# A change to a kernel

A Trainium2 kernel in raw Bass. Each change is traced through the code before it is run; then its result is given, and at the end why.

## The inputs

From the reference program:

~~~python
kernel_name = 'mk_perceiver_d4_seqx_r8_5e0c7f'
~~~

The reference program's inputs, by name, type and shape:

~~~text
x: float32 [128, 32, 128]
ctx_2048: float32 [128, 257, 256]
mask_BxS2_if0: int32 [128, 257]
L0_xattn_W_in: float32 [128, 128]
L0_xattn_b_in: float32 [128]
L0_xattn_g_res: float32 [128]
L0_xattn_g_init: float32 [256]
L0_attn_Wq: float32 [128, 128]
L0_attn_Wk: float32 [128, 32]
L0_attn_Wv: float32 [128, 32]
L0_attn_Wo: float32 [128, 128]
L0_ffn_w_q: float32 [128, 2048]
L0_ffn_bn_gamma: float32 [2048]
L0_ffn_bn_beta: float32 [2048]
L0_ffn_keys: float32 [8, 32, 2, 128]
L0_ffn_down_embed: float32 [1024, 128]
L0_ffn_up_embed: float32 [1024, 128]
L1_xattn_w_qkv: float32 [384, 128]
L1_xattn_w_proj: float32 [128, 128]
L1_xattn_b_proj: float32 [128]
L1_attn_W_in: float32 [128, 512]
L1_attn_conv_w: float32 [256, 1, 4]
L1_attn_W_x: float32 [256, 32]
L1_attn_W_dt: float32 [16, 256]
L1_attn_b_dt: float32 [256]
L1_attn_W_Bp: float32 [16, 256]
L1_attn_D_param: float32 [256]
L1_attn_W_out: float32 [256, 128]
L1_ffn_W_fc: float32 [512, 128]
L1_ffn_ln_w: float32 [512]
L1_ffn_ln_b: float32 [512]
L1_ffn_W_proj: float32 [128, 512]
L2_xattn_Wq: float32 [128, 1024]
L2_xattn_Wkv: float32 [256, 2048]
L2_xattn_null_kv: float32 [2, 64]
L2_xattn_Wout: float32 [1024, 128]
L2_xattn_ln_scale: float32 [128]
L2_xattn_ln_bias: float32 [128]
L2_attn_Wq: float32 [128, 128]
L2_attn_bq: float32 [128]
L2_attn_Wk: float32 [128, 128]
L2_attn_bk: float32 [128]
L2_attn_Wv: float32 [128, 128]
L2_attn_bv: float32 [128]
L2_attn_temperature: float32 [16, 1, 1]
L2_ffn_w1: float32 [512, 128]
L2_ffn_b1: float32 [512]
L2_ffn_w2: float32 [128, 512]
L2_ffn_b2: float32 [128]
L3_xattn_W_in: float32 [128, 128]
L3_xattn_b_in: float32 [128]
L3_xattn_g_res: float32 [128]
L3_xattn_g_init: float32 [256]
L3_attn_Wf: float32 [128, 1, 1]
L3_attn_Wi: float32 [128, 1, 1]
L3_attn_Wh: float32 [128, 1, 1]
L3_ffn_W_lin: float32 [128, 128]
L3_ffn_b_lin: float32 [128]
L3_ffn_gate_w: float32 [8, 128]
L3_ffn_left: float32 [8, 128, 4]
L3_ffn_right: float32 [8, 4, 128]
~~~

## The kernel

This version passes the check below. Parts that the changes do not touch are left out, as marked.

~~~python
from contextlib import ExitStack
import concourse.bass as bass
import numpy as np
from concourse import mybir
F32 = mybir.dt.float32
BF16 = mybir.dt.bfloat16
I32 = mybir.dt.int32
U32 = mybir.dt.uint32
ALU = mybir.AluOpType
ACT = mybir.ActivationFunctionType
X = mybir.AxisListType.X
XY = mybir.AxisListType.XY
# ... lines 13 to 18 left out
HEADS = 16
# ... lines 20 to 50 left out
class Core:
    def __init__(self, nc, dram, ctx):
# ... lines 53 to 58 left out
        self.eps = ctx.enter_context(nc.sbuf_tensor("eps", [P, 1], F32))
        self.half = ctx.enter_context(nc.sbuf_tensor("minus_half", [P, 1], F32))
        self.psum = ctx.enter_context(nc.psum_tensor("psum", [P, 8, 512], F32))
# ... lines 62 to 71 left out
class Front:
    def __init__(self, core, stage, name, S, bank, transposed=True, rms=False, pack=1):
        nc = core.nc
        self.core, self.nc, self.S, self.bank, self.rms, self.pack = core, nc, S, bank, rms, pack
# ... lines 76 to 84 left out
    def dve_moments(self, dve, n, only=None):
# ... lines 86 to 91 left out
    def pool_rstd(self, pool, n, only=None):
# ... lines 93 to 97 left out
        eps, half = spread_s(self.core.eps), spread_s(self.core.half)
# ... lines 99 to 106 left out
        self.nc.gpsimd.tensor_tensor(self.rstd[:, lo:hi, :], column(0), half, ALU.pow).then_inc(self.rstd_done, count)
    def dve_normalise(self, dve, n, only=None):
# ... lines 109 to 112 left out
    def pe_transpose(self, pe, n, only=None):
# ... lines 114 to 117 left out
    def act_copy(self, act, n, only=None):
# ... lines 119 to 133 left out
def start(core):
    nc, dram = core.nc, core.dram
    LOADS = 4
    with ExitStack() as st:
# ... lines 138 to 173 left out
        def _(pool):
            pool.wait_ge(const_in, 16)
            nc.gpsimd.memset(core.ones[:, :], 1.0)
            nc.gpsimd.memset(core.half[:, :], -0.5)
# ... lines 178 to 250 left out
def depool_cross(core, name):
    nc, dram = core.nc, core.dram
    S, PACK = 8, 4
    with ExitStack() as st:
# ... lines 255 to 317 left out
        def _(pe):
            pe.sem_inc(out_done, U)
            pe.sem_inc(added, U)
# ... lines 321 to 337 left out
def rotary_attention(core, name):
    nc, dram = core.nc, core.dram
    S = 4
    with ExitStack() as st:
# ... lines 342 to 351 left out
        prob = sb("prob", [P, S, HEADS, SEQ])
# ... lines 353 to 377 left out
        def _(pool):
            nc.gpsimd.memset(vbd[:, :, :, :], 0.0).then_inc(zeroed, 1)
            def step(it, more):
# ... lines 381 to 387 left out
                for s in range(S):
                    pool.wait_ge(summed, n + s + 1)
                    nc.gpsimd.tensor_tensor(prob[:, s, :, :], prob[:, s, :, :], per_row(total[:, s, :]),
# ... lines 391 to 396 left out
        def _(act):
            with act.Fori(0, TILES // S) as it:
# ... lines 399 to 404 left out
                for s in range(S):
                    act.wait_ge(shifted, n + s + 1)
                    nc.scalar.activation(prob[:, s, :, :], prob[:, s, :, :], ACT.Exp).then_inc(exped, 1)
# ... lines 408 to 415 left out
        def _(dve):
            def step(it, more):
# ... lines 418 to 428 left out
                for streams in ((0, 1), (2, 3)):
                    for s in streams:
                        dve.wait_ge(scored, n + s + 1)
                        nc.vector.tensor_tensor(prob[:, s, :, :], bank_b(s).rearrange("p (a w) -> p a w", w=SEQ), band,
                                                ALU.add)
                    dve.drain()
                    for s in streams:
                        nc.vector.tensor_reduce(top[:, s, :], prob[:, s, :, :], X, ALU.max)
                    dve.drain()
                    for s in streams:
                        nc.vector.tensor_tensor(prob[:, s, :, :], prob[:, s, :, :], per_row(top[:, s, :]),
                                                ALU.subtract).then_inc(shifted, 1)
                for streams in ((0, 1), (2, 3)):
                    for s in streams:
                        dve.wait_ge(exped, n + s + 1)
                        nc.vector.tensor_reduce(total[:, s, :], prob[:, s, :, :], X, ALU.add)
                    dve.drain()
                    for s in streams:
                        nc.vector.reciprocal(total[:, s, :], total[:, s, :]).then_inc(summed, 1)
                if more:
                    front.dve_moments(dve, n + S)
                    front.dve_normalise(dve, n + S)
                for s in range(S):
                    dve.wait_ge(out_done, n + s + 1)
                    add_to_x(core, n + s, bank_a(s)[:, 0:D]).then_inc(added, 1)
            front.dve_moments(dve, 0)
            front.dve_normalise(dve, 0)
            over_steps(dve, TILES // S, step)
        @block.tensor
        def _(pe):
            pe.wait_ge(w_in, 48)
            pe.sem_inc(mixed, S)
            pe.sem_inc(added, S)
            pe.sem_inc(vbd_in, 256)
            with pe.Fori(0, TILES // S) as it:
                n = it * S
                pe.wait_ge(added, n + S)
                front.pe_transpose(pe, n)
                for s in range(S):
                    pe.wait_ge(front.xnT_done, n + s + 1)
                    for f in range(4):
                        nc.tensor.matmul(bank_b(s)[:, f * P:(f + 1) * P], w_qk[:, f, :], front.xnT[:, s, :],
                                         start=True, stop=True)
                    nc.tensor.matmul(bank_a(s)[:, 0:G * 8], front.xnT[:, s, :], w_v[:, :], start=True,
                                     stop=True).then_inc(projected, 1)
                for s in range(S):
                    pe.wait_ge(masked, n + s + 1)
                    for b in range(BT):
                        last = nc.tensor.matmul(bank_b(s)[:, b * P:(b + 1) * P],
                                                q4[:, s, b, :, :].rearrange("p j w -> p (j w)"),
                                                kbd[:, s, b, :, :].rearrange("p j w -> p (j w)"), start=True, stop=True)
                    last.then_inc(scored, 1)
                for s in range(S):
                    pe.wait_ge(normal, n + s + 1)
                    for b in range(BT):
                        last = nc.tensor.transpose(bank_a(s)[:, b * P:(b + 1) * P],
                                                   prob[:, s, b * G:(b + 1) * G, :].rearrange("p g k -> p (g k)"),
                                                   core.c("ident"))
                    last.then_inc(turned, 1)
                pe.wait_ge(vbd_in, (it + 2) * 256)
                for s in range(S):
                    pe.wait_ge(probT_done, n + s + 1)
                    for b in range(BT):
                        last = nc.tensor.matmul(bank_b(s)[0:G * 8, b * P:(b + 1) * P], vbd[:, s, b, :], probT[:, s, b, :],
                                                start=True, stop=True)
                    last.then_inc(mixed, 1)
                for s in range(S):
                    pe.wait_ge(mixT_done, n + s + 1)
                    for h in range(G):
                        last = nc.tensor.matmul(bank_a(s)[:, 0:D], mixT[:, s, h, :], w_o[:, h, :], start=(h == 0),
                                                stop=(h == G - 1))
                    last.then_inc(out_done, 1)
def product_key_experts(core, name):
    nc, dram = core.nc, core.dram
    H, K, TOP, KG = 8, 32, 8, 16
    E = K * K
    with ExitStack() as outer:
        keep = lambda n, shape, dt=F32: outer.enter_context(nc.sbuf_tensor(f"{name}_{n}", shape, dt))
        w_sim = keep("w_sim", [D, KG * K])
        b_sim = keep("b_sim", [P, KG * K])
        down = keep("down", [D, E])
        up = keep("up", [P, E // P, D])
        experts_in = core.sem(f"{name}_experts_in")
        query_keys(core, name, w_sim, b_sim, down, up, experts_in)
        S, RING = 2, 4
        sb = keep
        sims = sb("sims", [P, S, KG, K])
        top = sb("top", [P, S, KG, TOP])
        pairs = sb("pairs", [P, H, TOP * TOP])
        best = sb("best", [P, S, H, TOP])
        shift = sb("shift", [P, H, TOP])
        total = sb("total", [P, S, H])
        share = sb("share", [P, RING, P])
        bias = sb("bias", [P, S, H])
        sums = sb("sums", [P, RING, K, K])
        prob = sb("prob", [P, RING, E])
        weight = sb("weight", [P, E])
        value = sb("value", [P, S, E])
# ... lines 527 to 532 stand in the diff
             "simmed", "sims_ready", "valued", "gelued", "cut", "exped", "inverted", "shared", "biased", "summed", "probs", "used",
             "kept", "mixed", "out_done"))
        block = outer.enter_context(nc.Block())
        def over_tiles(eng, phase):
            phase(0, 0, False, True)
            with eng.Fori(0, TILES // 2 - 1) as it:
                phase(1 + 2 * it, 1, True, True)
                phase(2 + 2 * it, 0, True, True)
            phase(TILES - 1, 1, True, False)
        @block.gpsimd
        def _(pool):
            def phase(t, s, before, after):
# ... lines 545 to 551 stand in the diff
                    if after and h == 0:
                        front.pool_rstd(pool, t + s, only=1 - s)
            front.pool_rstd(pool, 0, only=0)
            over_tiles(pool, phase)
        @block.scalar
        def _(act):
            def shift_exp(t):
                act.wait_ge(cut, t + 1)
                nc.scalar.activation(shift[:, :, :], shift[:, :, :], ACT.Exp).then_inc(exped, 1)
            def gelu(t, s):
                act.wait_ge(valued, t + 1)
                nc.scalar.activation(value[:, s, :], pair(2 * s), ACT.Gelu_apprx_tanh).then_inc(gelued, 1)
            def phase(t, s, before, after):
# ... lines 565 to 574 stand in the diff
                                         scale=total[:, s, h:h + 1]).then_inc(shared, 1)
                    if after and h == 2:
                        front.act_copy(act, t + s, only=1 - s)
                if after:
                    shift_exp(t + 1)
                    gelu(t + 1, 1 - s)
            front.act_copy(act, 0, only=0)
            shift_exp(0)
            gelu(0, 0)
            over_tiles(act, phase)
        @block.vector
        def _(dve):
            def add_bias(t, s):
                dve.wait_ge(simmed, t + 1)
                nc.vector.tensor_tensor(sims[:, s, :, :].rearrange("p g k -> p (g k)"), SIMS, b_sim[:, :],
                                        ALU.add).then_inc(sims_ready, 1)
                dve.drain()
            def tops(s, groups):
                for g in groups:
                    nc.vector.max(top[:, s, g, :], sims[:, s, g, :])
            def pair_sums(s):
                dve.drain()
                for h in range(H):
                    sx = top[:, s, h, :].rearrange("p (i j) -> p i j", j=1).to_broadcast([P, TOP, TOP])
                    sy = top[:, s, H + h, :].rearrange("p (i j) -> p i j", i=1).to_broadcast([P, TOP, TOP])
                    nc.vector.tensor_tensor(pairs[:, h, :].rearrange("p (i j) -> p i j", j=TOP), sx, sy, ALU.add)
                dve.drain()
            def bests(s):
                for h in range(H):
                    nc.vector.max(best[:, s, h, :], pairs[:, h, :])
                dve.drain()
                nc.vector.tensor_tensor(shift[:, :, :], best[:, s, :, :],
                                        best[:, s, :, 0:1].to_broadcast([P, H, TOP]), ALU.subtract).then_inc(cut, 1)
                nc.vector.tensor_scalar(bias[:, s, :], best[:, s, :, 0:1].rearrange("p h a -> p (h a)"), -1.0, None,
                                        ALU.mult).then_inc(biased, 1)
            def invert_totals(t, s):
                dve.wait_ge(exped, t + 1)
                nc.vector.tensor_reduce(total[:, s, :], shift[:, :, :], X, ALU.add)
                dve.drain()
                nc.vector.reciprocal(total[:, s, :], total[:, s, :]).then_inc(inverted, 1)
            def weigh(t, s):
                dve.wait_ge(gelued, t + 1)
                dve.wait_ge(used, (t + 1) * H + RING)
                nc.vector.tensor_tensor(weight[:, :], pair(2 * s), value[:, s, :], ALU.mult).then_inc(mixed, 1)
            def phase(t, s, before, after):
                o = 1 - s
# ... lines 621 to 630 stand in the diff
                        front.dve_normalise(dve, t + s, only=o)
                    if after and h == 3:
                        add_bias(t + 1, o)
                        tops(o, range(0, KG // 2))
                    if after and h == 4:
                        tops(o, range(KG // 2, KG))
                        pair_sums(o)
                    if after and h == 5:
                        bests(o)
                    if before and h == 6:
                        dve.wait_ge(out_done, t)
                        add_to_x(core, t - 1, OUT)
                if after:
                    invert_totals(t + 1, o)
            front.dve_moments(dve, 0, only=0)
            front.dve_normalise(dve, 0, only=0)
            add_bias(0, 0)
            tops(0, range(KG))
            pair_sums(0)
            bests(0)
            invert_totals(0, 0)
            over_tiles(dve, phase)
            weigh(TILES - 1, 1)
            dve.wait_ge(out_done, TILES)
            add_to_x(core, TILES - 1, OUT)
        @block.tensor
        def _(pe):
            def sim(t, s):
                pe.wait_ge(front.xnT_done, t + 1)
                nc.tensor.matmul(SIMS, front.xnT[:, s, :], w_sim[:, :], start=True, stop=True).then_inc(simmed, 1)
            def values(t, s):
                for c in range(E // P):
                    last = nc.tensor.matmul(pair(2 * s)[:, c * P:(c + 1) * P], down[:, c * P:(c + 1) * P],
                                            front.xnT[:, s, :], start=True, stop=True)
                last.then_inc(valued, 1)
            def output(t):
                pe.wait_ge(mixed, t + 1)
                for c in range(E // P):
                    last = nc.tensor.matmul(OUT, weight[:, c * P:(c + 1) * P], up[:, c, :], start=(c == 0), stop=(c == E // P - 1))
                last.then_inc(out_done, 1)
            def phase(t, s, before, after):
                o = 1 - s
# ... lines 673 to 681 stand in the diff
                    last.then_inc(used, 1)
                    if after and h == 1:
                        front.pe_transpose(pe, t + s, only=o)
                    if after and h == 2:
                        sim(t + 1, o)
                    if before and h == 3:
                        output(t - 1)
                    if after and h == 4:
# ... lines 690 to 696 stand in the diff
            over_tiles(pe, phase)
            output(TILES - 1)
def query_keys(core, name, w_sim, b_sim, down, up, experts_in):
    nc, dram = core.nc, core.dram
    S, KG, K = 4, 16, 32
    TOKENS = B * SEQ
    with ExitStack() as st:
        sb = lambda n, shape, dt=F32: st.enter_context(nc.sbuf_tensor(f"{name}_keys_{n}", shape, dt))
        w_q = sb("w_q", [D, KG * P])
        w_qT = sb("w_qT", [P, KG, D])
        keys = sb("keys", [P, KG, K])
        keys_s = sb("keys_s", [P, KG, K])
        gamma = sb("gamma", [P, KG])
        beta = sb("beta", [P, KG])
        zeros = sb("zeros", [P, P])
        gram = sb("gram", [D, D])
        mean = sb("mean", [D, 1])
        mean_row = sb("mean_row", [1, D])
        spread_w = sb("spread_w", [D, KG * P])
        var = sb("var", [P, KG])
        rstd = sb("rstd", [P, KG])
        shift = sb("shift", [P, KG])
        halves = sb("halves", [P, KG])
        front = Front(core, st, f"{name}1", S, None, transposed=False)
        names = ("wq_in", "zeroed", "added", "gram_done", "mean_done", "row_made", "row_done", "outer_made", "cov_done",
                 "cov_w", "cov_w_done", "stats_made", "var_done", "rstd_q", "keys_done", "sim_made")
        (wq_in, zeroed, added, gram_done, mean_done, row_made, row_done, outer_made, cov_done, cov_w, cov_w_done,
         stats_made, var_done, rstd_q, keys_done, sim_made) = (core.sem(f"{name}_{n}") for n in names)
        GRAM, MEAN = core.psum[:, 6, 0:D], core.psum[:, 7, 0:1]
        block = st.enter_context(nc.Block())
        @block.sync
        def _(sp):
            load(sp, [(w_q[:, :], dram[f"{name}_w_q"]), (w_qT[:, :, :], dram[f"{name}_w_q_T"]),
                      (keys[:, :, :], dram[f"{name}_keys"]), (gamma[:, :], dram[f"{name}_gamma"]),
                      (beta[:, :], dram[f"{name}_beta"])], wq_in)
            load(sp, [(down[:, :], dram[f"{name}_down_T"]), (up[:, :, :], dram[f"{name}_up"])], experts_in)
        @block.gpsimd
        def _(pool):
            nc.gpsimd.memset(zeros[:, :], 0.0).then_inc(zeroed, 1)
            nc.gpsimd.memset(halves[:, :], -0.5)
            with pool.Fori(0, TILES // S) as it:
                front.pool_rstd(pool, it * S)
            pool.wait_ge(var_done, 1)
            nc.gpsimd.tensor_tensor(rstd[:, :], var[:, :], halves[:, :], ALU.pow).then_inc(rstd_q, 1)
        @block.vector
        def _(dve):
            dve.sem_inc(added, S)
            with dve.Fori(0, TILES // S) as it:
                n = it * S
                front.dve_moments(dve, n)
                dve.wait_ge(added, n + S)
                front.dve_normalise(dve, n)
            dve.wait_ge(gram_done, 1)
            nc.vector.tensor_scalar(gram[:, :], GRAM, 1.0 / TOKENS, None, ALU.mult)
            nc.vector.tensor_scalar(mean[:, :], MEAN, 1.0 / TOKENS, None, ALU.mult).then_inc(mean_done, 1)
            dve.wait_ge(row_made, 1)
            nc.vector.tensor_copy(mean_row[:, :], core.psum[0:1, 0, 0:D]).then_inc(row_done, 1)
            dve.wait_ge(outer_made, 1)
            nc.vector.tensor_tensor(gram[:, :], gram[:, :], core.psum[:, 1, 0:D], ALU.subtract).then_inc(cov_done, 1)
            dve.wait_ge(cov_w, 1)
            for k in range(4):
                ins = nc.vector.tensor_tensor(spread_w[:, k * 512:(k + 1) * 512], w_q[:, k * 512:(k + 1) * 512],
                                              core.psum[:, k, :], ALU.mult)
            ins.then_inc(cov_w_done, 1)
            dve.wait_ge(stats_made, 1)
            nc.vector.tensor_scalar(var[:, :], core.psum[:, 4, 0:KG], LN_EPS, None, ALU.add).then_inc(var_done, 1)
            dve.wait_ge(rstd_q, 1)
            nc.vector.tensor_tensor(gamma[:, :], gamma[:, :], rstd[:, :], ALU.mult)
            dve.drain()
            nc.vector.tensor_tensor(shift[:, :], core.psum[:, 4, KG:2 * KG], gamma[:, :], ALU.mult)
            nc.vector.tensor_tensor(keys_s[:, :, :], keys[:, :, :],
                                    gamma[:, :].rearrange("p (g k) -> p g k", k=1).to_broadcast([P, KG, K]), ALU.mult)
            dve.drain()
            nc.vector.tensor_tensor(shift[:, :], beta[:, :], shift[:, :], ALU.subtract).then_inc(keys_done, 1)
            dve.wait_ge(sim_made, 1)
            nc.vector.tensor_copy(w_sim[:, :], core.psum[:, 2, :])
            nc.vector.tensor_copy(b_sim[:, :], core.psum[:, 3, :])
        @block.tensor
        def _(pe):
            pe.wait_ge(zeroed, 1)
# ... lines 777 to 809 left out
def context_attention(core, name):
    nc, dram = core.nc, core.dram
    KEYS = CTX + SEQ
    scale = 8 ** -0.5
    with ExitStack() as outer:
        keep = lambda n, shape, dt=F32: outer.enter_context(nc.sbuf_tensor(f"{name}_{n}", shape, dt))
# ... lines 816 to 826 left out
        prob = keep("prob", [P, 2, 2, KEYS])
# ... lines 828 to 884 left out
        def _(act):
            def exps(t, u):
                s = u % 2
                act.wait_ge(maxed, t * UNITS + u + 1)
                for g in range(2):
                    ins = nc.scalar.activation(prob[:, s, g, :], scores(s)[:, g, :], ACT.Exp,
                                               bias=nmax[:, s, g:g + 1], accum_out=total[:, s, g:g + 1])
                ins.then_inc(exped, 1)
            def scales(t, u):
                s = u % 2
                act.wait_ge(inverted, t * UNITS + u + 1)
                for g in range(ACT_GROUPS):
                    ins = nc.scalar.activation(prob[:, s, g, 0:2 * P], prob[:, s, g, 0:2 * P], ACT.Copy,
# ... lines 898 to 912 left out
        def _(dve):
# ... lines 914 to 916 left out
            def scales(t, u):
# ... lines 918 to 921 left out
                for g in range(ACT_GROUPS, 2):
                    nc.vector.tensor_scalar(prob[:, s, g, 0:2 * P], prob[:, s, g, 0:2 * P], total[:, s, g:g + 1],
                                            None, ALU.mult)
                nc.vector.tensor_tensor(end[:, s, :, 0:KEYS - 2 * P], prob[:, s, :, 2 * P:KEYS],
# ... lines 926 to 954 left out
        def _(pe):
# ... lines 956 to 965 left out
            def tile(t, last):
                n = t * UNITS
                for u in range(UNITS):
# ... lines 969 to 971 left out
                    for g in range(2):
                        for k in range(2):
                            nc.tensor.transpose(turned_bank(s)[:, k, g, :], prob[:, s, g, k * P:(k + 1) * P], core.c("ident"))
# ... lines 975 to 994 left out
            pe.sem_inc(mixed, UNITS)
            pe.sem_inc(tile_done, 1)
# ... lines 997 to 1000 left out
def own_qkv(core, name, qT, kT, v, scale, w_in, w_proj, b_proj):
    nc, dram = core.nc, core.dram
    S, U = 8, 2
    with ExitStack() as st:
# ... lines 1005 to 1035 left out
        def _(pe):
            pe.wait_ge(w_in, 48)
            pe.sem_inc(q_done, U)
# ... lines 1039 to 1050 left out
def gated_scan(core, name):
    nc, dram = core.nc, core.dram
    V, W, C, N = 2, 4, 2, 512
    S = V * W
    R = 16
    with ExitStack() as st:
# ... lines 1057 to 1100 left out
        def _(act):
            act.wait_ge(wts_in, 128)
            with act.Fori(0, STEPS) as it:
# ... lines 1104 to 1124 left out
                for v in range(V):
                    for c in range(C):
                        act.wait_ge(dt_read, n + v * C + c + 1)
                        nc.scalar.activation(soft[:, v, c, :], bank(v, 1 + c), ACT.Abs, bias=b_dt[:, c:c + 1])
                act.drain()
                for v in range(V):
                    nc.scalar.activation(soft[:, v, :, :], soft[:, v, :, :], ACT.Exp, scale=-1.0)
                act.drain()
                for v in range(V):
                    nc.scalar.activation(soft[:, v, :, :], soft[:, v, :, :], ACT.Ln, bias=1.0).then_inc(soft_done, 1)
        @block.vector
        def _(dve):
            dve.wait_ge(wts_in, 128)
            def step(it, more):
                n = it * V * C
                for v in range(V):
# ... lines 1141 to 1149 left out
                    dve.sem_inc(conv_done, C)
# ... lines 1151 to 1189 left out
        def _(pe):
            pe.wait_ge(wts_in, 128)
            pe.sem_inc(added, V)
# ... lines 1193 to 1225 left out
def ternary_ffn(core, name):
    nc, dram = core.nc, core.dram
    S, H = 4, 512
    C = H // P
    with ExitStack() as st:
# ... lines 1231 to 1256 left out
        def _(pool):
            def step(it, more):
# ... lines 1259 to 1263 left out
                for s in range(S):
                    nc.gpsimd.tensor_tensor(h_rstd[:, s, :], h_var[:, s, :], core.half[:, :],
# ... lines 1266 to 1327 left out
        def _(pe):
# ... lines 1329 to 1336 left out
            pe.sem_inc(added, S)
# ... lines 1338 to 1357 left out
def wide_context_attention(core, name):
    with ExitStack() as outer:
        keep = lambda n, shape, dt=F32: outer.enter_context(core.nc.sbuf_tensor(f"{name}_{n}", shape, dt))
# ... lines 1361 to 1452 left out
def transposed_tokens(core, name, xnT):
    nc = core.nc
    S, U = 8, 2
    with ExitStack() as st:
# ... lines 1457 to 1476 left out
        def _(pe):
            pe.sem_inc(front.xnT_done, S)
# ... lines 1479 to 1481 left out
def wide_attention(core, name, st, m_h, u_h, w_null, v_null, last_rows, xnT):
    nc, dram = core.nc, core.dram
    KEYS = CTX + 1
# ... lines 1485 to 1493 left out
    prob = sb("prob", [P, 2, 2, KEYS])
# ... lines 1495 to 1565 left out
    def _(pool):
# ... lines 1567 to 1572 left out
        def add_normalised(t):
# ... lines 1574 to 1576 left out
            nc.gpsimd.tensor_tensor(z_var[:, 1:2], z_var[:, 0:1], core.half[:, :], ALU.pow)
# ... lines 1578 to 1597 left out
    def _(act):
        def exps(t, u):
            s = u % 2
            act.wait_ge(maxed, t * UNITS + u + 1)
            for g in range(2):
                ins = nc.scalar.activation(prob[:, s, g, :], scores(s)[:, g, :], ACT.Exp,
                                           bias=nmax[:, s, g:g + 1], accum_out=total[:, s, g:g + 1])
# ... lines 1605 to 1629 left out
    def _(dve):
# ... lines 1631 to 1638 left out
        def scales(t, u):
# ... lines 1640 to 1643 left out
            for g in range(2):
                nc.vector.tensor_scalar(prob[:, s, g, 0:2 * P], prob[:, s, g, 0:2 * P], total[:, s, g:g + 1], None, ALU.mult)
            nc.vector.tensor_tensor(tail[:, s, :].rearrange("p (g k) -> p g k", g=2), prob[:, s, :, 2 * P:KEYS],
# ... lines 1647 to 1683 left out
    def _(pe):
# ... lines 1685 to 1715 left out
        def tile(t, p, before, after):
            n = t * UNITS
            for u in range(UNITS):
                b, s = u // 2, u % 2
                pe.wait_ge(scaled, n + u + 1)
                for g in range(2):
                    for k in range(2):
                        nc.tensor.transpose(TURNED[:, k * 2 * P + g * P:k * 2 * P + (g + 1) * P],
                                            prob[:, s, g, k * P:(k + 1) * P], core.c("ident"))
# ... lines 1725 to 1748 left out
        pe.sem_inc(mixed, UNITS)
        pe.sem_inc(scored, 4)
        pe.sem_inc(q_out, 1)
        pe.sem_inc(out_done, 1)
        pe.sem_inc(z_used, 1)
# ... lines 1754 to 1760 left out
def folded_attention(core, name):
    nc, dram = core.nc, core.dram
    S = 4
    CH = S * BT
    with ExitStack() as st:
# ... lines 1766 to 1770 left out
        bias = sb("bias", [P, 3 * D])
# ... lines 1772 to 1779 left out
        prob = sb("prob", [P, S, HEADS, SEQ])
# ... lines 1781 to 1792 left out
        with nc.Block() as block:
            @block.sync
            def _(sp):
                load(sp, [(w[:, :], dram[f"{name}_Wqkv"]), (bias[:, :], dram[f"{name}_bqkv"].to_broadcast([P, 3 * D])),
# ... lines 1797 to 1808 left out
            def _(act):
                act.sem_inc(qkv_done, S)
# ... lines 1811 to 1813 left out
            def _(dve):
                dve.wait_ge(w_in, 48)
                nc.vector.tensor_scalar(head4[:, :], core.c("head4"), temp[:, :], None, ALU.mult)
                def step(it, more):
# ... lines 1818 to 1821 left out
                    for s in range(S):
                        dve.wait_ge(projected, it * S + s + 1)
                        nc.vector.tensor_tensor(qkv[:, ds(it * S + s, 1), :, :].rearrange("p t f d -> p (t f d)"),
                                                bank_b(s)[:, 0:3 * D], bias[:, :], ALU.add).then_inc(qkv_done, 1)
# ... lines 1826 to 1841 left out
        def _(sp):
            def load_rows(step, half):
                for f in range(3):
                    sp.dma_start(rows[:, half, f, :, :], folded(qkv_dram[f, ds(step * CH, CH), :])).then_inc(
                        rows_in[half], 16)
# ... lines 1847 to 1852 left out
            with sp.Fori(0, TILES // S // 2 - 1) as pair:
                for half in range(2):
                    step_out(pair * 2 + half)
                    load_rows(pair * 2 + half + 2, half)
# ... lines 1857 to 1861 left out
        def _(pool):
            with pool.Fori(0, TILES // S // 2) as pair:
                for half in range(2):
                    n = (pair * 2 + half) * S
                    for s in range(S):
                        if s == 0:
                            pool.wait_ge(rows_in[half], (pair + 1) * 48)
                        pool.wait_ge(scored, n + s + 1)
                        here = slice(s * BT, (s + 1) * BT)
                        a, m = spread(rows[:, half, 1, here, :], head4[:, :], SEQ)
                        nc.gpsimd.tensor_tensor(k4[:, s, :, :, :], a, m, ALU.mult)
                        a, m = spread(rows[:, half, 2, here, :], core.c("group"), SEQ)
                        nc.gpsimd.tensor_tensor(vbd[:, s, :, :, :], a, m, ALU.mult).then_inc(masked, 1)
        @block.scalar
        def _(act):
            act.sem_inc(res_done, S)
            with act.Fori(0, TILES // S // 2) as pair:
                for half in range(2):
                    n = (pair * 2 + half) * S
                    for s in range(S):
                        act.wait_ge(masked, n + s + 1)
                        q = rows[:, half, 0, s * BT:(s + 1) * BT, :].rearrange("p b (a w) -> p b a w", a=1)
                        nc.scalar.copy(q4[:, s, :, :, :], q.to_broadcast([P, BT, G, SEQ])).then_inc(q4_done, 1)
                    for s in range(S):
                        act.wait_ge(shifted, n + s + 1)
                        nc.scalar.activation(prob[:, s, :, :], prob[:, s, :, :], ACT.Exp).then_inc(exped, 1)
# ... lines 1888 to 1892 left out
        def _(dve):
            mask = core.c("group").rearrange("p (a j w) -> p a j w", a=1, w=1).to_broadcast([P, BT * G, G, 8])
            with dve.Fori(0, TILES // S) as it:
# ... lines 1896 to 1901 left out
                for streams in ((0, 1), (2, 3)):
# ... lines 1903 to 1906 left out
                    for s in streams:
                        nc.vector.tensor_tensor(prob[:, s, :, :], bank_b(s).rearrange("p (a w) -> p a w", w=SEQ),
                                                per_row(top[:, s, :]), ALU.subtract).then_inc(shifted, 1)
                for streams in ((0, 1), (2, 3)):
                    for s in streams:
                        dve.wait_ge(exped, n + s + 1)
                        nc.vector.tensor_reduce(total[:, s, :], prob[:, s, :, :], X, ALU.add)
# ... lines 1914 to 1917 left out
                    for s in streams:
                        nc.vector.tensor_tensor(prob[:, s, :, :], prob[:, s, :, :], per_row(total[:, s, :]),
# ... lines 1920 to 1923 left out
        def _(pe):
            pe.sem_inc(scored, S)
            with pe.Fori(0, TILES // S) as it:
# ... lines 1927 to 1941 left out
                for s in range(S):
                    pe.wait_ge(normal, n + s + 1)
                    pe.wait_ge(qbd_done, n + s + 1)
                    for b in range(BT):
                        for g in range(G):
                            last = nc.tensor.matmul(bank_b(s)[g * 32:(g + 1) * 32, b * 32:(b + 1) * 32],
                                                    qbd[:, s, b * G + g, :, :].rearrange("p j w -> p (j w)"),
                                                    prob[:, s, b * G + g, :], start=True, stop=True)
                    last.then_inc(mixed, 1)
def quantised_ffn(core, name):
    nc, dram = core.nc, core.dram
    S, H = 4, 512
    C = H // P
    ROUND = 1.5 * 2.0 ** 23
    with ExitStack() as st:
# ... lines 1957 to 2108 left out
        def _(pe):
            pe.wait_ge(w_in, 64)
            pe.sem_inc(gelued, S)
            pe.sem_inc(added, S)
# ... lines 2113 to 2137 left out
def min_gru(core, name):
    nc, dram = core.nc, core.dram
    S, U = 8, 2
    N = S // U * P
    with ExitStack() as st:
# ... lines 2143 to 2167 left out
        def _(act):
            act.wait_ge(w_in, 16)
            with act.Fori(0, TILES // S) as it:
# ... lines 2171 to 2177 left out
                for u in range(U):
                    nc.scalar.activation(soft[:, u, :, :], soft[:, u, :, :], ACT.Exp, scale=-1.0)
                act.drain()
                for u in range(U):
                    nc.scalar.activation(soft[:, u, :, :], soft[:, u, :, :], ACT.Ln, bias=1.0).then_inc(softs, 1)
# ... lines 2183 to 2237 left out
def lora_experts(core, name):
    nc, dram = core.nc, core.dram
    S, E, R = 4, 8, 4
    with ExitStack() as st:
        sb = lambda n, shape, dt=F32: st.enter_context(nc.sbuf_tensor(f"{name}_{n}", shape, dt))
        w = sb("w", [D, D])
        w_gate = sb("w_gate", [D, E + E * R])
        right = sb("right", [E * R, D])
        b_lin = sb("b_lin", [1, D])
        gate = sb("gate", [P, S, E])
        best = sb("best", [P, S, E])
        index = sb("index", [P, S, E], U32)
        index_f = sb("index_f", [P, S, E])
        chosen = sb("chosen", [P, S, 2, E])
        total = sb("total", [P, S, 1])
        narrow = sb("narrow", [P, S, E, R])
        narrowT = sb("narrowT", [E * R, S, P])
# ... lines 2255 to 2269 left out
        def _(act):
            with act.Fori(0, TILES // S) as it:
                n = it * S
                front.act_copy(act, n)
                for s in range(S):
                    act.wait_ge(shifted, n + s + 1)
                    nc.scalar.activation(gate[:, s, :], gate[:, s, :], ACT.Exp,
                                         accum_out=total[:, s, :]).then_inc(exped, 1)
                for s in range(S):
                    act.wait_ge(turned, n + s + 1)
                    nc.scalar.copy(narrowT[:, s, :], bank_a(s)[0:E * R, 0:P]).then_inc(narrowT_done, 1)
        @block.vector
        def _(dve):
            def step(it, more):
                n = it * S
                for s in range(S):
                    dve.wait_ge(gated, n + s + 1)
                    nc.vector.tensor_copy(gate[:, s, :], bank_a(s)[:, P:P + E])
                dve.drain()
                for s in range(S):
                    nc.vector.max(best[:, s, :], gate[:, s, :])
                dve.drain()
                for s in range(S):
                    nc.vector.max_index(index[:, s, :], best[:, s, :], gate[:, s, :])
                dve.drain()
                nc.vector.tensor_copy(index_f[:, :, :], index[:, :, :])
                for s in range(S):
                    nc.vector.tensor_scalar(gate[:, s, :], gate[:, s, :], best[:, s, 0:1], None,
# ... lines 2298 to 2314 left out
                for s in range(S):
                    weight = gate[:, s, :].rearrange("p (e r) -> p e r", r=1).to_broadcast([P, E, R])
                    nc.vector.tensor_tensor(narrow[:, s, :, :],
                                            bank_a(s)[:, P + E:P + E + E * R].rearrange("p (e r) -> p e r", r=R),
# ... lines 2319 to 2329 left out
        def _(pe):
            pe.wait_ge(w_in, 64)
            with pe.Fori(0, TILES // S) as it:
                n = it * S
                front.pe_transpose(pe, n)
                for s in range(S):
                    pe.wait_ge(front.xnT_done, n + s + 1)
                    nc.tensor.matmul(bank_a(s)[:, P:P + E + E * R], front.xnT[:, s, :], w_gate[:, :], start=True,
                                     stop=True).then_inc(gated, 1)
                for s in range(S):
                    pe.wait_ge(weighted, n + s + 1)
                    nc.tensor.transpose(bank_a(s)[0:E * R, 0:P],
# ... lines 2342 to 2359 left out
        core = Core(nc, dram, ctx)
# ... lines 2361 to 2453 left out
~~~

## The check

Each version is built for the chip and then run in the instruction-level simulator with its race detector on. The run must end, and the outputs must be finite and agree with the reference within bounds. A version can fail by a data race, a semaphore race, a deadlock, NaN or inf, wrong values, a read of memory that it has not written, or a refusal by the build. The simulator fills memory that was never written with NaN and refuses most reads of bytes that still belong to an earlier tile. The race detector takes semaphore waits and drains, with what follows from them, as order. Queue order serves between TensorE's matmuls and transposes, except in the row-tile case below; on another engine it does not order a compute instruction's write after an earlier compute instruction's read, whatever the distance. It also counts as data races, when nothing orders them, two engines on one PSUM bank and 32-partition quadrant, reads included; two matmuls from different row tiles of one tiling mode into one bank and quadrant; and two Pool instructions in which different Q7 cores both read or both write the same 16 partitions, the cores being counted from each operand's start partition. A wait on an engine's compute instruction covers its earlier compute instructions. Most reads of SBUF or PSUM bytes last written under another tensor's name are refused, padding included.

## Change 1, to the kernel above

~~~diff
--- before.py
+++ after.py
@@ -527,6 +527,9 @@
         pair = lambda k: core.psum[:, k:k + 2, :].rearrange("p a w -> p (a w)")
         SIMS = core.psum[:, 6, :]
         OUT = core.psum[:, 7, P:P + D]
+        HALVES, HALF = 2, E // 2
+        raw_prob = lambda k: core.psum[:, 4 + k, :]
+        half = lambda t, k: t[:, k * HALF:(k + 1) * HALF]
         front = Front(core, outer, f"{name}2", S, lambda s: core.psum[:, 7, 0:P])
         (simmed, sims_ready, valued, gelued, cut, exped, inverted, shared, biased, summed, probs, used, kept, mixed,
          out_done) = (core.sem(f"{name}_{n}") for n in (
@@ -545,7 +548,7 @@
                 for h in range(H):
                     if h == 0:
                         pool.wait_ge(sims_ready, t + 1)
-                    pool.wait_ge(kept, t * H + h + 1)
+                    pool.wait_ge(kept, (t * H + h + 1) * HALVES)
                     sx = sims[:, s, h, :].rearrange("p (i j) -> p i j", j=1).to_broadcast([P, K, K])
                     sy = sims[:, s, H + h, :].rearrange("p (i j) -> p i j", i=1).to_broadcast([P, K, K])
                     nc.gpsimd.tensor_tensor(sums[:, h % RING, :, :], sx, sy, ALU.add).then_inc(summed, 1)
@@ -565,12 +568,14 @@
                 for h in range(H):
                     if h == 0:
                         act.wait_ge(biased, t + 1)
-                    act.wait_ge(used, t * H + h + 1)
                     act.wait_ge(summed, t * H + h + 1)
-                    nc.scalar.activation(prob[:, h % RING, :], sums[:, h % RING, :, :].rearrange("p i j -> p (i j)"),
-                                         ACT.Exp, bias=bias[:, s, h:h + 1]).then_inc(probs, 1)
+                    for k in range(HALVES):
+                        act.wait_ge(kept, (t * H + h - 1 + RING) * HALVES + k + 1)
+                        nc.scalar.activation(raw_prob(k), half(sums[:, h % RING, :, :].rearrange("p i j -> p (i j)"), k),
+                                             ACT.Exp, bias=bias[:, s, h:h + 1]).then_inc(probs, 1)
                     if h == 0:
                         act.wait_ge(inverted, t + 1)
+                    act.wait_ge(used, t * H + h + 1)
                     nc.scalar.activation(share[:, h % RING, :], core.c("ident"), ACT.Copy,
                                          scale=total[:, s, h:h + 1]).then_inc(shared, 1)
                     if after and h == 2:
@@ -621,10 +626,12 @@
                 if after:
                     front.dve_moments(dve, t + s, only=o)
                 for h in range(H):
-                    dve.wait_ge(probs, t * H + h + 1)
-                    nc.vector.scalar_tensor_tensor(
-                        prob[:, h % RING, :], sums[:, h % RING, :, :].rearrange("p i j -> p (i j)"),
-                        best[:, s, h, TOP - 1:TOP], prob[:, h % RING, :], ALU.is_ge, ALU.mult).then_inc(kept, 1)
+                    dve.wait_ge(used, t * H + h + 1)
+                    for k in range(HALVES):
+                        dve.wait_ge(probs, (t * H + h) * HALVES + k + 1)
+                        nc.vector.scalar_tensor_tensor(
+                            half(prob[:, h % RING, :], k), half(sums[:, h % RING, :, :].rearrange("p i j -> p (i j)"), k),
+                            best[:, s, h, TOP - 1:TOP], raw_prob(k), ALU.is_ge, ALU.mult).then_inc(kept, 1)
                     if before and h == 0:
                         weigh(t - 1, o)
                     if after and h == 1:
@@ -673,9 +680,10 @@
                 for h in range(H):
                     if h == 0:
                         pe.wait_ge(gelued, t + 1)
-                    pe.wait_ge(kept, t * H + h + 1 + RING)
                     pe.wait_ge(shared, t * H + h + 1)
                     for c in range(E // P):
+                        if c % 4 == 0:
+                            pe.wait_ge(kept, (t * H + h + RING) * HALVES + c // 4 + 1)
                         last = nc.tensor.matmul(pair(2 * s)[:, c * P:(c + 1) * P], prob[:, h % RING, c * P:(c + 1) * P],
                                                 share[:, h % RING, :], start=(h == 0 and c % 4 == 0),
                                                 stop=(h == H - 1 and c % 4 == 3))
@@ -690,7 +698,7 @@
                         values(t + 1, o)
             pe.wait_ge(experts_in, 32)
             pe.sem_inc(used, RING)
-            pe.sem_inc(kept, RING)
+            pe.sem_inc(kept, RING * HALVES)
             front.pe_transpose(pe, 0, only=0)
             sim(0, 0)
             values(0, 0)
~~~

### Trace

1. The diff by hunk.
 - Names: `HALVES = 2`, `HALF = 512`, `raw_prob(k)` = PSUM bank 4+k, and `half(t, k)` = a 512-column slice.
 - Pool: the wait on `kept` before writing `sums[h % RING]` is scaled by 2.
 - ACT: Exp now writes banks 4 and 5 in two halves, each behind a `kept` wait. The `used` wait moves to just before the `share` write. `probs` gets two increments per head.
 - DVE: new wait on `used`, two waits on `probs`. Two `scalar_tensor_tensor` write halves of `prob[h % RING]`, with `kept` twice per head.
 - PE: the `kept` wait moves into the chunk loop, at c = 0 and c = 4.
 - PE prologue: `kept` starts at 8 instead of 4.

2. Shapes and legality. E = K*K = 1024, so each half is 512 fp32, or 2 KiB, one bank. `raw_prob(k)` is [P, 512]. Both `half(...)` operands are 2-D views sliced to [P, 512], as `pair(2 * s)[:, ...]` is already sliced after a rearrange. ACT writes fp32 to PSUM, a legal 4-byte write. On DVE, in0 (`sums`) is in SBUF, the scalar (`best`) is in SBUF and in1 (`raw_prob`) is in PSUM. The Trainium skill's page on PSUM allows a VectorE instruction at most one tensor input from PSUM, and there is exactly one. In the changed lines GpSimd touches only `sims` and `sums`. No SBUF tensor is added.

3. Who else holds banks 4 and 5? `pair(0)` is banks 0-1, `pair(2)` is 2-3, `SIMS` is 6, and `OUT` and the front are in 7. `query_keys` reads bank 4 through `core.psum[:, 4, ...]`, but in its own Block. Its DVE reads of bank 4 precede `keys_done`, and DVE then waits for `sim_made`. The experts' first `add_bias` and its `probs` wait come later on the same DVE queue. Could the new ACT write overtake that old read? ACT's first head waits `biased >= 1`, which DVE increments in `bests(0)`, after every DVE instruction of `query_keys`. A wait on an engine's compute instruction covers its earlier compute instructions, so this closes even without the block's end.

4. ACT write of `raw_prob(k)` against DVE's read. Let i = t*H+h. The wait is `kept >= (i-1+4)*2+k+1` = 2i+7+k. With the initial 8, this asks for 2i-1+k finished halves.
 - i=0: 7 and 8, met by the prologue.
 - i=1: 9, so half (0,0) has been read; 10, so half (0,1).
 - i=8 (t=1, h=0): 23, or 15 halves, so (7,0) has been read.
 - The last head follows the same formula.
 So bank 4+k is rewritten only after its reader. DVE reads after `probs >= 2i+k+1`, exactly the Exp of that half. ACT in bank 5 while DVE is in bank 4 is two banks, no collision.

5. DVE write of `prob[i%4]` against PE's read. `used` starts at 4, and `used >= i+1` asks for i-3 finished heads. For i=4 that is head 0, the previous reader of slot 0. For i=8 it is head 4. PE increments `used` on its last matmul, and the PSUM page puts matmul completion in program order. ACT no longer touches `prob`, so moving its `used` wait loses nothing there. `share[i%4]` keeps `used >= i+1` directly in front of its write.

6. PE reads. `kept >= (i+4)*2 + c//4 + 1`: for i=0, c=0 the value is 9 (first half), and at c=4 it is 10. Chunks 0-3 read columns 0:512, chunks 4-7 read 512:1024, matching the halves. For i=8: 25 and 26, with 8+16+1 and 8+16+2 after those halves. The start flags are untouched, so each bank still opens at h=0 with c%4=0.

7. Pool writes of `sums[i%4]`. `kept >= 2(i+1)` asks for 2i-6 halves, that is heads 0..i-4 complete. For i=4 it is 10, head 0's both halves. DVE's reads are covered. ACT's reads of the same slot came before `probs`, which DVE awaited before each half. Closed for both readers.

8. Can different increments meet a wait on `kept`? PE adds 8 once, then only DVE adds. DVE's first add needs `probs >= 1`, which needs ACT to have passed `kept >= 7`, possible only through PE's 8. The two sources are ordered. `used` is incremented by PE alone and `probs` by ACT alone. As to counter size, `kept` ends at 16*TILES+8, while `vbd_in` in `rotary_attention` is awaited up to about 64*TILES.

9. Deadlock, now that ACT may lead DVE by only one head. Steady phase t:
 - DVE h=0 needs Exp halves of head 0. ACT needs the halves of the previous head, already consumed by DVE. Then `weigh(t-1)` needs `used >= t*H+4`, all of tile t-1's heads. Their `kept` and `shared` precede, and PE's tail after h=4 needs nothing from DVE's phase t.
 - DVE h=1 needs ACT h=1, which needs `kept` of head 0, issued before `weigh`. `dve_normalise` needs Pool's rstd after head 0's sums, which needs head i-4 and `sims_ready` from the previous phase's `add_bias`.
 - ACT h=2 issues its halves and `share`, then `act_copy` needs PE's transpose after head 1, which needs normalise. All are earlier.
 - DVE h=2 has its halves already. DVE h=3 needs ACT past `act_copy`. `add_bias` needs `sim` after PE head 2.
 - PE h=3 `output(t-1)` needs `mixed >= t`, from DVE h=0. DVE h=6 needs `out_done >= t`.
 - At the end ACT's `shift_exp(t+1)` needs `cut` from DVE h=5, and DVE's `invert_totals` needs that Exp.
 No cycle. In the first phase the prologue calls supply `inverted >= 1`, and `used` at 4 lets ACT and DVE begin. The last phase drops the `after` parts together on all engines.

10. Are protections lost with the removed waits? `value[o]` is rewritten by `gelu(t+1)` after ACT has awaited `kept` of head 6, which covers `weigh(t-1)`. `pair(2 * o)` is rewritten by `values` at h=4, after `output(t-1)` awaited `mixed`. `bias[o]` and `total[o]` are rewritten by DVE after `probs` of phase t, covering ACT's reads in phase t-1. `best[o]`, read as a scalar by DVE's own earlier instruction, is rewritten after a `probs` wait whose Exp awaited the later `kept`, and drains also stand between. ACT's rewrite of its own banks is ordered through the same chain.

11. DVE's own neighbours: the two half instructions write disjoint columns, and neither reads what the other wrote. `best[o]` written at h=5 is first used next phase, after the `dve.drain()` in `invert_totals`. In the first phase `invert_totals(0, 0)` supplies it.

12. Values: the same Exp with the same bias, the same threshold comparison and product in fp32, only staged through PSUM. Every byte of a half is written by ACT before DVE reads it.

13. Weighing: no fault was found. The riskiest new access is ACT's reuse of banks 4 and 5 one head later. It is closed by `act.wait_ge(kept, (t * H + h - 1 + RING) * HALVES + k + 1)`, with `kept` attached to the reading instruction. `front`'s helper bodies are partly left out, but the change does not alter their calls. The forecast is a pass.

Verdict before the run: it passes the check (chance of passing: 93 in 100).

### Result

The version passed the check. It also gave the right result on a Trainium2 chip.

## Why change 1 passed

A near version failed with a data race:

~~~text
RaceCondition: Single-core race (core 0)
WRITE(L0_ffn_share) without proper synchronization with prior op READ(L0_ffn_share) which is PE instruction #990, but this WRITE is only synchronized with PE instructions through #982.
Prior Instruction I-2597 :  PE Matmult out=[dt.float32@psum_set+896:[[4096, 128], [1, 128]]] in=[dt.float32@L0_ffn_share_set+384:[[512, 128], [1, 128]], dt.float32@L0_ffn_prob_set+3968:[[4096, 128], [1, 128]]] start_tensor_calc=False stop_tensor_calc=False tile_size=(128, 128) tile_position=(0, 0)  update:S[L0_ffn_used]++1
[cut]
~~~

From that version to this one:

~~~diff
--- before.py
+++ after.py
@@ -576,4 +576,5 @@
                     if h == 0:
                         act.wait_ge(inverted, t + 1)
+                    act.wait_ge(used, t * H + h + 1)
                     nc.scalar.activation(share[:, h % RING, :], core.c("ident"), ACT.Copy,
                                          scale=total[:, s, h:h + 1]).then_inc(shared, 1)
~~~

The easiest place to break is the reuse of `share`. Before the change, ACT waited on `used` ahead of Exp, and that wait also covered the `share` write. Exp now goes to PSUM, and `act.wait_ge(used, t * H + h + 1)` directly before the Copy is the one wait that protects `share[:, h % RING, :]` at every head.

The chain through `kept` falls one head short. With i = t*H+h, ACT's second-half `kept` wait covers DVE through head i-1. DVE entered that head after `used >= i`; less the initial 4, that is PE heads through i-5. The slot's last reader is head i-4. At some heads another wait happens to cover it: at h=2 the `kept` wait reaches past `weigh(t - 1)`, which awaited all of tile t-1's heads. At h=7 nothing does.

The near version lacks the line, and its message shows exactly this gap. PE is ordered through #982, but the read is #990, eight matmuls later, which is one head (E // P = 8). The offset `share_set+384` is slot 3, and `prob_set+3968` is slot 3, chunk 7: the matmul that increments `used`.

The restored wait, `used >= i+1`, covers head i-4. The deciding rule comes from the check's text and the message: another engine's overwrite needs a wait that covers the earlier read. That one wait on the last matmul suffices agrees with the Trainium skill's TensorE page, where matmuls complete in program order.

The trace in hindsight. The forecast was right. Step 5 decided it: it kept `share[i%4]` behind `used >= i+1` and counted heads through i-4, although it did not work out that `kept` alone stops at i-5.

Step 11 is false in "is first used next phase": `bests(o)` itself reads `best` at h=5, after its own `dve.drain()`, to form `shift` and `bias`. That drain keeps the read safe.

Step 13 called the reuse of banks 4 and 5 the riskiest access; the near run broke at `share`. The pass settles the no-cycle argument of step 9 in the simulator, and the chip run gave the right result. Step 9's place for `dve_normalise` and step 10's for `values` can be read from the listing and the diff together; only the bodies of `front`'s helpers, with their waits, are partly left out.

To carry over. When a change moves one buffer off a ring and relocates its wait, check every other ring buffer that the same wait covered, and count whether the remaining chain of semaphores reaches its last reader or stops one turn short.
